# A change to a kernel

A Trainium2 kernel in raw Bass. Each change is traced through the code before it is run; then its result is given, and at the end why.

## The inputs

From the reference program:

~~~python
kernel_name = 'mk_dlrm_tower_d1_rec_r8_07d3df'
~~~

The reference program's inputs, by name, type and shape:

~~~text
dense_ctx: float32 [512, 16]
ids: int32 [512, 27]
tbl_0: float32 [1250, 128]
tbl_1: float32 [125000, 128]
tbl_2: float32 [1000, 128]
tbl_3: float32 [1000, 128]
tbl_4: float32 [12500, 128]
tbl_5: float32 [1250, 128]
tbl_6: float32 [1250, 128]
tbl_7: float32 [1250, 128]
tbl_8: float32 [12500, 128]
tbl_9: float32 [1250, 128]
tbl_10: float32 [1250, 128]
tbl_11: float32 [12500, 128]
tbl_12: float32 [1000, 128]
tbl_13: float32 [1250, 128]
tbl_14: float32 [12500, 128]
tbl_15: float32 [12500, 128]
tbl_16: float32 [1000, 128]
tbl_17: float32 [1000, 128]
tbl_18: float32 [12500, 128]
tbl_19: float32 [1000, 128]
tbl_20: float32 [12500, 128]
tbl_21: float32 [12500, 128]
tbl_22: float32 [1250, 128]
tbl_23: float32 [1250, 128]
tbl_24: float32 [1000, 128]
tbl_25: float32 [1000, 128]
tbl_26: float32 [1250, 128]
W_top1: float32 [367, 512]
b_top1: float32 [512]
W_top2: float32 [512, 256]
b_top2: float32 [256]
W_top3: float32 [256, 1]
~~~

## The kernel

This version passes the check below.

~~~python
import concourse.bass as bass
import concourse.mybir as mybir
from contextlib import ExitStack
F32 = mybir.dt.float32
F32R = mybir.dt.float32r
I32 = mybir.dt.int32
I16 = mybir.dt.int16
ALU = mybir.AluOpType
ACT = mybir.ActivationFunctionType
P = 128
BATCH, D, DENSE = 512, 128, 16
H1, H2 = 512, 256
ROWS = [1250, 125000, 1000, 1000, 12500, 1250, 1250, 1250, 12500, 1250, 1250, 12500, 1000, 1250,
        12500, 12500, 1000, 1000, 12500, 1000, 12500, 12500, 1250, 1250, 1000, 1000, 1250]
NF = len(ROWS)
BLOCKS = BATCH // P
TP = P
NS = 12
SMALL = ([f for f in range(NF) if ROWS[f] == 1000] + [f for f in range(NF) if ROWS[f] == 1250])[:NS]
BIG = [f for f in range(NF) if f not in SMALL]
ORDER = BIG + SMALL[-1:] + SMALL[:-1]
NB = len(BIG)
SLOT = [ORDER.index(f) for f in SMALL]
COLS = [slice(0, BATCH)] * (NS - 1) + [slice(2 * P, BATCH)]
WIDTH = [cols.stop - cols.start for cols in COLS]
CHUNKS = [-(-ROWS[f] // TP) for f in SMALL]
MAXCH = max(CHUNKS)
PIECES = [[(0, 2), (2, 4), (4, CHUNKS[t])] if t == 0 else [(0, 4), (4, CHUNKS[t])] if t == 1 else [(0, CHUNKS[t])]
          for t in range(NS)]
WARM = 10
PIECE0 = [sum(len(p) for p in PIECES[:t]) for t in range(NS)]
HI_OF = [[PIECE0[t] + 1 + [first <= ch < end for first, end in PIECES[t]].index(True) for ch in range(CHUNKS[t])]
         for t in range(NS)]
RUN = 4
RUNS = [[(r, min(r + RUN, b)) for a, b in PIECES[t] for r in range(a, b, RUN)] for t in range(NS)]
RUNS_DONE = [sum(len(runs) for runs in RUNS[:t + 1]) for t in range(NS)]
RUN_OF = [n for n, run in enumerate(run for t in range(NS) for run in RUNS[t]) for _ in range(*run)]
KINDS = sorted(set(CHUNKS))
DONE = [sum(CHUNKS[:t + 1]) for t in range(NS)]
BYACT = [2] * (NS - 4) + [1, 2] * 2
ACT_HOTS = [sum(BYACT[:t]) for t in range(NS)]
DVE_HOTS = [sum(CHUNKS[:t]) - ACT_HOTS[t] for t in range(NS)]
LO_CUTS = [[2, 4, 6, 8]] * 2 + [[CHUNKS[t] * (n + 1) / (CHUNKS[t] // 2 - 1) for n in range(CHUNKS[t] // 2 - 1)]
                                for t in range(2, NS)]
LOS = [[(round(a * D), round(b * D)) for a, b in zip([0] + ends, ends)] for ends in LO_CUTS]
LOS_DONE = [sum(len(los) for los in LOS[:t]) for t in range(NS)]
LOWAT = [[min(2 * n + 1, CHUNKS[t] - BYACT[t] - 1) for n in range(len(LOS[t]))] for t in range(NS)]
RAWS, SPLITS, HOTS, EBANKS = 4, 3, 16, 3
GROUP = 4
GATHERED = [NB + 1] * 2 + [NB] * 2
GROUPS = [[list(range(q, min(q + GROUP, GATHERED[c]))) for q in range(0, GATHERED[c], GROUP)]
          for c in range(BLOCKS)]
NG = len(GROUPS[0])
BEFORE = {2: (0, 0), 4: (0, 1), 5: (0, 2), 7: (0, 3), 8: (1, 0), 9: (1, 1), 10: (1, 2)}
LAST = NS - 1
EMB_USES = ([use for t in range(LAST) for use in ([BEFORE[t]] if t in BEFORE else []) + [t]]
            + [(1, 3), (2, 0), (2, 1), "z0", (2, 2), "z1", (2, 3), (3, 0), (3, 1), "z2", (3, 2), (3, 3), "z3"])
DVE_COPIES = [(2, NG - 1), (3, NG - 1)]
USE = {what: n for n, what in enumerate(EMB_USES)}
BLOCK_USES = [USE[LAST - 1] + 1] + [USE[c, NG - 1] + 1 for c in range(1, BLOCKS)]
ND = NF - 1
FOLDS = ND // 2
NPAIR = FOLDS * NF
ZW = NPAIR + DENSE
KCH = [(k, min(P, ZW - k)) for k in range(0, ZW, P)]
LANES = 32
QUADS = P // LANES
PITCH = 32
AT = [[2 * (16 * (g // 8) + (g - s) % 4 * 4 + s) + g // 4 % 2 for g in range(LANES)] for s in range(QUADS)]
SAMPLE = [s * LANES + g for e in range(P) for s in range(QUADS) for g in range(LANES) if AT[s][g] == e]
DIAGONALS = 6
GCOLS = LANES // 2 * ND
def pair_rows():
    rows = []
    for k in range(FOLDS):
        for p in range(NF):
            a, b = (p, k + 1) if p <= k else (NF - 1 - p, NF - 1 - k)
            i, j = sorted((ORDER[a], ORDER[b]))
            rows.append(j * (j - 1) // 2 + i)
    return rows + list(range(NPAIR, ZW))
def build(nc, ids, small_ids, small_tables, tables, dense, w1, b1, w2, b2, w3, out):
    ctx = ExitStack()
    with ctx:
        def sb(name, shape, dt=F32):
            return ctx.enter_context(nc.sbuf_tensor(name, shape, dt))
        def ps(name, shape):
            return ctx.enter_context(nc.psum_tensor(name, shape, F32))
        def sem(name):
            return ctx.enter_context(nc.semaphore(name))
        idx = sb("idx", [P, BLOCKS, NF], I32)
        sids = sb("sids", [TP, RAWS, BATCH], I16)
        raw = sb("raw", [TP, RAWS, MAXCH * D])
        hi = sb("hi", [TP, SPLITS, MAXCH * D], F32R)
        lo = sb("lo", [TP, SPLITS, MAXCH * D], F32R)
        hot = sb("hot", [TP, HOTS, BATCH], F32R)
        blank = sb("blank", [P, BATCH], F32R)
        square = sb("square", [TP, 2, BATCH])
        z = raw[:, 1:3, :].rearrange("p t m -> p (t m)")[:, 0:BLOCKS * ZW].rearrange("p (c k) -> p c k", k=ZW)
        dots = raw[:, 0, 0:ND * LANES].rearrange("p (j l) -> p j l", l=LANES)
        h1t = square[:, 0, :].rearrange("p (m b) -> p m b", b=P)
        negrow = sb("negrow", [TP, len(KINDS), MAXCH])
        rowid = sb("rowid", [TP, len(KINDS), MAXCH])
        ident = sb("ident", [P, P])
        upper = sb("upper", [P, FOLDS, NF])
        got = sb("got", [P, sum(GATHERED), D])
        et = sb("et", [P, BATCH // 2, PITCH, 2])
        zt = sb("zt", [P, len(KCH), P])
        h2t = sb("h2t", [P, H2 // P, P])
        y = sb("y", [1, P, BLOCKS])
        w1s = sb("w1s", [P, len(KCH), H1])
        w2s = sb("w2s", [P, H1 // P, H2])
        w3s = sb("w3s", [P, H2 // P])
        b1s = sb("b1s", [P, H1 // P])
        b2s = sb("b2s", [P, H2 // P])
        emb = [ps(f"emb{i}", [P, BATCH]) for i in range(EBANKS)]
        gram = ps("gram", [P, 2, 512])
        hid = [ps(f"hid{i}", [P, 2, 256]) for i in range(2)]
        tail = ps("tail", [P, 512])
        hid2 = [tail[:, 0:P], hid[0][:, 0, P:2 * P]]
        def group_views(c, g):
            slots = GROUPS[c][g]
            return (et[:, c * P // 2:(c + 1) * P // 2, slots[0]:slots[-1] + 1, :],
                    emb[USE[c, g] % EBANKS][:, 0:len(slots) * P].rearrange("p (q b two) -> p b q two", b=P // 2, two=2))
        def look_up_bank(t):
            return hid[1][:, :, :].rearrange("p i m -> p (i m)")[:, 0:WIDTH[t]] if t == LAST else emb[USE[t] % EBANKS][:, :]
        def uses_copied(engine, uses):
            by_dve = sum(what in DVE_COPIES for what in EMB_USES[:uses])
            zs = sum(isinstance(what, str) for what in EMB_USES[:uses])
            engine.wait_ge(emb_copied, uses - by_dve - zs)
            if by_dve:
                engine.wait_ge(emb_copied_dve, by_dve)
            if zs:
                engine.wait_ge(zt_copied, len(KCH) * zs)
        def z_lines(c):
            return z[:, c, 0:NPAIR].rearrange("p (k i) -> p k i", i=NF)
        idx_in = sem("idx_in")
        table_in = [sem(f"table_in{n}") for n in range(sum(len(p) for p in PIECES))]
        sids_in = [sem(f"sids_in{t}") for t in range(NS)]
        dense_in = sem("dense_in")
        w1_in, w2_in, vec_in = sem("w1_in"), sem("w2_in"), sem("vec_in")
        filled, consts, rows_made = sem("filled"), sem("consts"), sem("rows_made")
        gram_cleared, et_cleared, blank_made = sem("gram_cleared"), sem("et_cleared"), sem("blank_made")
        hi_made, lo_made = sem("hi_made"), sem("lo_made")
        hot_made, act_hot_made, runs_used = sem("hot_made"), sem("act_hot_made"), sem("runs_used")
        squared, warmed = sem("squared"), sem("warmed")
        emb_full, emb_copied, emb_copied_dve = sem("emb_full"), sem("emb_copied"), sem("emb_copied_dve")
        last_copied = sem("last_copied")
        gathered = [[sem(f"gathered{c}_{g}") for g in range(NG)] for c in range(BLOCKS)]
        gram_full, dots_made = sem("gram_full"), sem("dots_made")
        folded, z_made = sem("folded"), sem("z_made")
        zt_full, zt_copied = sem("zt_full"), sem("zt_copied")
        h1_full, h1_made = sem("h1_full"), sem("h1_made")
        h2_full, h2_made, h2_high_made = sem("h2_full"), sem("h2_made"), sem("h2_high_made")
        y_full, y_copied, y_out = sem("y_full"), sem("y_copied"), sem("y_out")
        block = ctx.enter_context(nc.Block())
        @block.sync
        def _(sp):
            sp.dma_start(idx[:, :, :], ids.rearrange("(p c) f -> p c f", c=BLOCKS)).then_inc(idx_in, 16)
            for t in range(NS):
                if t >= RAWS:
                    sp.wait_ge(runs_used, RUNS_DONE[t - RAWS])
                sp.dma_start(sids[:, t % RAWS, :], small_ids[t, :].partition_broadcast(TP)).then_inc(sids_in[t], 16)
                for n, (a, b) in enumerate(PIECES[t]):
                    sp.dma_start(raw[:, t % RAWS, a * D:b * D],
                                 small_tables[t][:, a * D:b * D]
                                 ).then_inc(table_in[PIECE0[t] + n], 16)
                if t == 8:
                    sp.dma_start(w1s[:, :, :], w1.rearrange("(n p) m -> p n m", p=P)).then_inc(w1_in, 16)
                    sp.dma_start(w2s[:, :, :], w2.rearrange("(k p) m -> p k m", p=P)).then_inc(w2_in, 16)
                    sp.dma_start(w3s[:, :], w3).then_inc(vec_in, 16)
                    sp.dma_start(b1s[:, :], b1).then_inc(vec_in, 16)
                    sp.dma_start(b2s[:, :], b2).then_inc(vec_in, 16)
            sp.wait_ge(runs_used, RUNS_DONE[LAST - 1])
            sp.dma_start(z[:, :, NPAIR:ZW], dense.rearrange("(p c) d -> p c d", c=BLOCKS)).then_inc(dense_in, 16)
            sp.wait_ge(y_copied, BLOCKS)
            sp.dma_start(out.rearrange("b o -> o b"), y[:, :, :].rearrange("o p c -> o (p c)")).then_inc(y_out, 16)
            sp.wait_ge(y_out, 16)
        @block.gpsimd
        def _(pool):
            for n, ch in enumerate(KINDS):
                nc.gpsimd.iota(rowid[:, n, 0:ch], pattern=[[1, ch]], base=0, channel_multiplier=ch,
                               allow_small_or_imprecise_dtypes=True).then_inc(rows_made, 1)
                nc.gpsimd.iota(negrow[:, n, 0:ch], pattern=[[-1, ch]], base=0, channel_multiplier=-ch,
                               allow_small_or_imprecise_dtypes=True).then_inc(rows_made, 1)
            nc.gpsimd.memset(ident[:, :], 0.0).then_inc(filled, 1)
            nc.gpsimd.memset(upper[:, :, :], 0.0).then_inc(filled, 1)
            pool.wait_ge(filled, 2)
            nc.gpsimd.affine_select(out=ident[:, :], in_=ident[:, :], compare_op=ALU.not_equal, fill=1.0,
                                    base=0, pattern=[[-1, P]], channel_multiplier=1).then_inc(consts, 1)
            nc.gpsimd.affine_select(out=upper[:, :, :], in_=upper[:, :, :], compare_op=ALU.is_ge, fill=1.0,
                                    base=0, pattern=[[1, FOLDS], [-1, NF]], channel_multiplier=0).then_inc(consts, 1)
            pool.wait_ge(idx_in, 16)
            for c in range(BLOCKS):
                for g, slots in enumerate(GROUPS[c]):
                    for q in slots:
                        pool.indirect_dma_start(got[:, sum(GATHERED[:c]) + q, :], None, tables[ORDER[q]][:, :],
                                                bass.IndirectOffsetOnAxis(idx[:, c, ORDER[q]:ORDER[q] + 1], 0)
                                                ).then_inc(gathered[c][g], 16)
        @block.scalar
        def _(act):
            def split_high(t):
                if t >= SPLITS:
                    act.wait_ge(runs_used, RUNS_DONE[t - SPLITS])
                for n, (a, b) in enumerate(PIECES[t]):
                    act.wait_ge(table_in[PIECE0[t] + n], 16)
                    nc.scalar.activation(hi[:, t % SPLITS, a * D:b * D], raw[:, t % RAWS, a * D:b * D],
                                         ACT.Copy).then_inc(hi_made, 1)
            def copy_small(t):
                act.wait_ge(runs_used, RUNS_DONE[t])
                pairs = slice(COLS[t].start // 2, COLS[t].stop // 2)
                nc.scalar.activation(et[:, pairs, SLOT[t], :], look_up_bank(t).rearrange("p (b two) -> p b two", two=2),
                                     ACT.Copy
                                     ).then_inc(last_copied if t == LAST else emb_copied, 1)
            def copy_group(c, g):
                act.wait_ge(emb_full, c * NG + g + 1)
                nc.scalar.activation(*group_views(c, g), ACT.Copy).then_inc(emb_copied, 1)
            def one_hots(t):
                act.wait_ge(sids_in[t], 16)
                for i in range(BYACT[t]):
                    ch, m = CHUNKS[t] - BYACT[t] + i, ACT_HOTS[t] + i
                    if m == 0:
                        act.wait_ge(warmed, 1)
                    if m >= 2:
                        act.wait_ge(act_hot_made, m - 1)
                    nc.scalar.activation(square[:, m % 2, 0:WIDTH[t]], sids[:, t % RAWS, COLS[t]], ACT.Square,
                                         bias=negrow[:, KINDS.index(CHUNKS[t]), ch:ch + 1]
                                         ).then_inc(squared, 1)
                for i in range(BYACT[t]):
                    n, m = DONE[t] - BYACT[t] + i, ACT_HOTS[t] + i
                    act.wait_ge(squared, m + 1)
                    if n >= HOTS:
                        act.wait_ge(runs_used, RUN_OF[n - HOTS] + 1)
                    nc.scalar.activation(hot[:, n % HOTS, 0:WIDTH[t]], square[:, m % 2, 0:WIDTH[t]], ACT.Relu,
                                         bias=1.0, scale=-1.0).then_inc(act_hot_made, 1)
            def fold_first(c):
                act.wait_ge(dots_made, 2 * c + 1)
                nc.scalar.activation(z_lines(c), dots[:, 0:FOLDS, 0:NF], ACT.Copy).then_inc(folded, 1)
            def relu_1(c, half):
                act.wait_ge(h1_full, 2 * c + half + 1)
                for i in range(2):
                    m = 2 * half + i
                    last = nc.scalar.activation(h1t[:, m, :], hid[half][:, i, 0:P], ACT.Relu,
                                                bias=b1s[:, m:m + 1])
                last.then_inc(h1_made, 1)
            def relu_2(c):
                act.wait_ge(h2_full, 2 * c + 1)
                nc.scalar.activation(h2t[:, 0, :], hid2[0], ACT.Relu, bias=b2s[:, 0:1]).then_inc(h2_made, 1)
            act.wait_ge(rows_made, 2 * len(KINDS))
            nc.scalar.activation(square[:, 0, 0:1], negrow[:, 0, 0:1], ACT.Square).then_inc(warmed, 1)
            split_high(0)
            one_hots(0)
            for t in range(LAST):
                split_high(t + 1)
                if t in BEFORE:
                    copy_group(*BEFORE[t])
                one_hots(t + 1)
                copy_small(t)
            act.wait_ge(vec_in, 48)
            copy_group(1, 3)
            copy_group(2, 0)
            copy_small(LAST)
            fold_first(0)
            copy_group(2, 1)
            relu_1(0, 0)
            relu_1(0, 1)
            fold_first(1)
            relu_2(0)
            copy_group(2, 2)
            relu_1(1, 0)
            relu_1(1, 1)
            fold_first(2)
            relu_2(1)
            copy_group(3, 0)
            copy_group(3, 1)
            relu_1(2, 0)
            copy_group(3, 2)
            relu_1(2, 1)
            fold_first(3)
            relu_2(2)
            relu_1(3, 0)
            relu_1(3, 1)
            relu_2(3)
        @block.vector
        def _(dve):
            nc.vector.memset(blank[:, :].bitcast(F32), 0.0).then_inc(blank_made, 1)
            nc.vector.memset(gram[:, :, :], 0.0).then_inc(gram_cleared, 1)
            nc.vector.memset(et[:, (BATCH - P) // 2:BATCH // 2, NF:PITCH, :], 0.0).then_inc(et_cleared, 1)
            dve.wait_ge(rows_made, 2 * len(KINDS))
            for t in range(NS):
                dve.wait_ge(sids_in[t], 16)
                for ch in range(CHUNKS[t] - BYACT[t]):
                    for n, (a, b) in enumerate(LOS[t]):
                        if ch == LOWAT[t][n]:
                            dve.wait_ge(hi_made, HI_OF[t][(b - 1) // D])
                            nc.vector.tensor_tensor(
                                lo[:, t % SPLITS, a:b], raw[:, t % RAWS, a:b],
                                hi[:, t % SPLITS, a:b].bitcast(F32), ALU.subtract).then_inc(lo_made, 1)
                    n = DONE[t] - CHUNKS[t] + ch
                    if n >= HOTS:
                        dve.wait_ge(runs_used, RUN_OF[n - HOTS] + 1)
                    nc.vector.tensor_scalar(hot[:, n % HOTS, 0:WIDTH[t]], sids[:, t % RAWS, COLS[t]],
                                            rowid[:, KINDS.index(CHUNKS[t]), ch:ch + 1], None,
                                            ALU.is_equal).then_inc(hot_made, 1)
            def relu_2_high(c):
                dve.wait_ge(h2_full, 2 * c + 2)
                nc.vector.tensor_scalar(h2t[:, 1, :], hid2[1], b2s[:, 1:2], 0.0, ALU.add, ALU.max
                                        ).then_inc(h2_high_made, 1)
            def copy_last_group(c):
                dve.wait_ge(emb_full, (c + 1) * NG)
                nc.vector.tensor_copy(*group_views(c, NG - 1)).then_inc(emb_copied_dve, 1)
            def copy_y(c):
                dve.wait_ge(y_full, c + 1)
                nc.vector.tensor_copy(y[:, :, c], tail[0:1, H2:H2 + P]).then_inc(y_copied, 1)
            def make_z(c):
                dve.wait_ge(gram_full, c + 1)
                if c:
                    dve.wait_ge(z_made, c)
                    dve.wait_ge(folded, c)
                for a, b in ((0, FOLDS), (FOLDS, ND)):
                    nc.vector.transpose(
                        dots[:, a:b, :].rearrange("p j (h g) -> p j h g", h=2),
                        gram[:, :, 0:GCOLS].rearrange("p h (g j) -> p j h g", j=ND)[:, a:b]
                    ).then_inc(dots_made, 1)
                dve.wait_ge(dots_made, 2 * c + 2)
                dve.wait_ge(folded, c + 1)
                nc.vector.copy_predicated(z_lines(c), upper[:, :, :].bitcast(I32),
                                          dots[:, ND - 1:FOLDS - 1:-1, NF - 1::-1]).then_inc(z_made, 1)
            def copy_zt(c):
                dve.wait_ge(zt_full, c + 1)
                zbank = emb[USE[f"z{c}"] % EBANKS]
                for n, (k, rows) in enumerate(KCH):
                    nc.vector.tensor_copy(zt[0:rows, n, :], zbank[0:rows, n * P:(n + 1) * P]).then_inc(zt_copied, 1)
            dve.wait_ge(consts, 2)
            dve.wait_ge(vec_in, 48)
            make_z(0)
            copy_zt(0)
            make_z(1)
            relu_2_high(0)
            copy_zt(1)
            copy_last_group(2)
            copy_y(0)
            make_z(2)
            relu_2_high(1)
            copy_zt(2)
            copy_y(1)
            copy_last_group(3)
            make_z(3)
            relu_2_high(2)
            copy_zt(3)
            copy_y(2)
            relu_2_high(3)
            copy_y(3)
        @block.tensor
        def _(pe):
            def look_up_run(t, run):
                a, b = RUNS[t][run]
                bank = look_up_bank(t)
                if run == 0 and t < LAST and USE[t] >= EBANKS:
                    uses_copied(pe, USE[t] - EBANKS + 1)
                pe.wait_ge(hi_made, HI_OF[t][a])
                for ch in range(a, b):
                    act_ch = ch - (CHUNKS[t] - BYACT[t])
                    if act_ch < 0:
                        pe.wait_ge(hot_made, DVE_HOTS[t] + ch + 1)
                    else:
                        pe.wait_ge(act_hot_made, ACT_HOTS[t] + act_ch + 1)
                    nc.tensor.matmul(bank, hi[:, t % SPLITS, ch * D:(ch + 1) * D],
                                     hot[:, (DONE[t] - CHUNKS[t] + ch) % HOTS, 0:WIDTH[t]],
                                     start=(ch == 0), stop=False)
                pe.wait_ge(lo_made, LOS_DONE[t] + sum(first < b * D for first, _ in LOS[t]))
                for ch in range(a, b):
                    last = nc.tensor.matmul(bank, lo[:, t % SPLITS, ch * D:(ch + 1) * D],
                                            hot[:, (DONE[t] - CHUNKS[t] + ch) % HOTS, 0:WIDTH[t]],
                                            start=False, stop=(ch == CHUNKS[t] - 1))
                last.then_inc(runs_used, 1)
            def transpose_group(c, g):
                n = USE[c, g]
                pe.wait_ge(gathered[c][g], 16 * len(GROUPS[c][g]))
                if n >= EBANKS:
                    uses_copied(pe, n - EBANKS + 1)
                for i, q in enumerate(GROUPS[c][g]):
                    last = nc.tensor.transpose(emb[n % EBANKS][:, i * P:(i + 1) * P], got[:, sum(GATHERED[:c]) + q, :],
                                               ident[:, :])
                last.then_inc(emb_full, 1)
            def enter_block(c):
                uses_copied(pe, BLOCK_USES[c])
                if c == 2:
                    pe.wait_ge(last_copied, 1)
                if c:
                    pe.wait_ge(dots_made, 2 * c)
            def diagonal_dots(c):
                enter_block(c)
                pe.wait_ge(et_cleared, 1)
                for n in range(DIAGONALS):
                    g, b = 4 * n, c * P + AT[0][4 * n]
                    nc.tensor.matmul(
                        gram[:, g // 16, g % 16 * ND:(g % 16 + QUADS) * ND],
                        et[:, b // 2:b // 2 + QUADS, :, b % 2].rearrange("p b f -> p (b f)"),
                        et[:, b // 2:b // 2 + QUADS, 1:NF, b % 2],
                        start=True, stop=True)
            def some_dots(c, quarter, diagonals=0):
                if quarter == 0 and not diagonals:
                    enter_block(c)
                for g in range(quarter * LANES // 4, (quarter + 1) * LANES // 4):
                    for s in range(QUADS):
                        if g < 4 * diagonals and g % 4 == s:
                            continue
                        b = c * P + AT[s][g]
                        last = nc.tensor.matmul(
                            gram[s * LANES:s * LANES + ND, g // 16, g % 16 * ND:(g % 16 + 1) * ND],
                            et[:, b // 2, 0:ND, b % 2], et[:, b // 2, 1:NF, b % 2], start=True, stop=True)
                if quarter == 3:
                    last.then_inc(gram_full, 1)
            def transpose_z(c):
                if c == 0:
                    pe.wait_ge(dense_in, 16)
                pe.wait_ge(z_made, c + 1)
                n = USE[f"z{c}"]
                zbank = emb[n % EBANKS]
                uses_copied(pe, n - EBANKS + 1)
                for n, (k, rows) in enumerate(KCH):
                    last = nc.tensor.transpose(zbank[0:rows, n * P:(n + 1) * P], z[:, c, k:k + rows],
                                               ident[:, :])
                last.then_inc(zt_full, 1)
            def layer_1_part(c, m):
                half, i = divmod(m, 2)
                if c and i == 0:
                    pe.wait_ge(h1_made, 2 * (c - 1) + half + 1)
                    if half == 0:
                        pe.wait_ge(h2_high_made, c)
                for n, (k, rows) in enumerate(KCH):
                    if m == 0:
                        pe.wait_ge(zt_copied, len(KCH) * c + n + 1)
                    last = nc.tensor.matmul(hid[half][:, i, 0:P], w1s[0:rows, n, m * P:(m + 1) * P],
                                            zt[0:rows, n, :], start=(n == 0), stop=(n == len(KCH) - 1))
                if i == 1:
                    last.then_inc(h1_full, 1)
            def layer_1(c, half):
                layer_1_part(c, 2 * half)
                layer_1_part(c, 2 * half + 1)
            def layer_2(c, half):
                if c and half == 0:
                    pe.wait_ge(y_copied, c)
                pe.wait_ge(h1_made, 2 * c + half + 1)
                for m in range(H2 // P):
                    for k in range(2 * half, 2 * half + 2):
                        last = nc.tensor.matmul(hid2[m], w2s[:, k, m * P:(m + 1) * P], h1t[:, k, :],
                                                start=(k == 0), stop=(k == H1 // P - 1))
                    if half == 1:
                        last.then_inc(h2_full, 1)
            def layer_3(c):
                for k in range(H2 // P):
                    pe.wait_ge((h2_made, h2_high_made)[k], c + 1)
                    last = nc.tensor.matmul(tail[0:1, H2:H2 + P], w3s[:, k:k + 1], h2t[:, k, :],
                                            start=(k == 0), stop=(k == H2 // P - 1))
                last.then_inc(y_full, 1)
            pe.wait_ge(blank_made, 1)
            for _ in range(WARM):
                nc.tensor.matmul(tail[:, :], blank[:, 0:P], blank[:, :], start=True, stop=True)
            pe.wait_ge(consts, 2)
            for t in range(LAST):
                if t in BEFORE:
                    transpose_group(*BEFORE[t])
                for run in range(len(RUNS[t])):
                    look_up_run(t, run)
            pe.wait_ge(gram_cleared, 1)
            look_up_run(LAST, 0)
            some_dots(0, 0)
            look_up_run(LAST, 1)
            some_dots(0, 1)
            transpose_group(1, 3)
            some_dots(0, 2)
            transpose_group(2, 0)
            look_up_run(LAST, 2)
            some_dots(0, 3)
            transpose_group(2, 1)
            pe.wait_ge(w1_in, 16)
            pe.wait_ge(w2_in, 16)
            pe.wait_ge(vec_in, 48)
            some_dots(1, 0)
            transpose_z(0)
            some_dots(1, 1)
            layer_1(0, 0)
            some_dots(1, 2)
            layer_1(0, 1)
            some_dots(1, 3)
            layer_2(0, 0)
            layer_2(0, 1)
            transpose_group(2, 2)
            transpose_z(1)
            layer_3(0)
            transpose_group(2, 3)
            layer_1(1, 0)
            some_dots(2, 0)
            layer_1_part(1, 2)
            some_dots(2, 1)
            layer_1_part(1, 3)
            some_dots(2, 2)
            layer_2(1, 0)
            some_dots(2, 3)
            layer_2(1, 1)
            transpose_group(3, 0)
            transpose_group(3, 1)
            transpose_z(2)
            layer_3(1)
            transpose_group(3, 2)
            layer_1(2, 0)
            layer_1_part(2, 2)
            pe.addr_align(256, max_nops=0)
            transpose_group(3, 3)
            layer_1_part(2, 3)
            diagonal_dots(3)
            for quarter in range(4):
                some_dots(3, quarter, DIAGONALS)
            layer_2(2, 0)
            layer_2(2, 1)
            transpose_z(3)
            layer_3(2)
            layer_1(3, 0)
            layer_1(3, 1)
            layer_2(3, 0)
            layer_2(3, 1)
            layer_3(3)
def kernel(**inputs):
    import numpy as np
    import concourse.bacc as bacc
    from concourse.bass_utils import run_bass_kernel_spmd
    def padded(a, rows):
        out = np.zeros((rows,) + a.shape[1:], a.dtype)
        out[:len(a)] = a
        return out
    given = {name: np.asarray(a) for name, a in inputs.items()}
    ids = given["ids"].reshape(P, BLOCKS, NF)[SAMPLE]
    arrays = {
        "ids": ids.reshape(BATCH, NF),
        "small_ids": ids.transpose(2, 1, 0).reshape(NF, BATCH)[SMALL].astype(np.int16),
        "dense": given["dense_ctx"],
        "w1": padded(given["W_top1"][pair_rows()], len(KCH) * P),
        "b1": given["b_top1"].reshape(H1 // P, P).T,
        "w2": given["W_top2"],
        "b2": given["b_top2"].reshape(H2 // P, P).T,
        "w3": given["W_top3"].reshape(H2 // P, P).T,
    }
    for f in ORDER[:GATHERED[0]]:
        arrays[f"tbl_{f}"] = given[f"tbl_{f}"]
    for t, f in enumerate(SMALL):
        arrays[f"small_{t}"] = padded(given[f"tbl_{f}"], CHUNKS[t] * TP).reshape(TP, CHUNKS[t] * D)
    arrays = {f"in_{k}": np.ascontiguousarray(a) for k, a in arrays.items()}
    nc = bacc.Bacc("TRN2", target_bir_lowering=False, num_devices=1)
    aps = {name[3:]: nc.dram_tensor(name, a.shape, mybir.dt.from_np(a.dtype), kind="ExternalInput").ap()
           for name, a in arrays.items()}
    out = nc.dram_tensor("out_y", (BATCH, 1), F32, kind="ExternalOutput").ap()
    tables = {f: aps.pop(f"tbl_{f}") for f in ORDER[:GATHERED[0]]}
    small_tables = [aps.pop(f"small_{t}") for t in range(NS)]
    build(nc, tables=tables, small_tables=small_tables, out=out, **aps)
    return run_bass_kernel_spmd(nc, [arrays], core_ids=[0]).results[0]["out_y"]
~~~

## The check

Each version is built for the chip and then run in the instruction-level simulator with its race detector on. The run must end, and the outputs must be finite and agree with the reference within bounds. A version can fail by a data race, a semaphore race, a deadlock, NaN or inf, wrong values, a read of memory that it has not written, or a refusal by the build. The simulator fills memory that was never written with NaN and refuses most reads of bytes that still belong to an earlier tile.

## Change 1, to the kernel above

~~~diff
--- before.py
+++ after.py
@@ -15,13 +15,13 @@
 NF = len(ROWS)
 BLOCKS = BATCH // P
 TP = P
-NS = 12
+NS = 11
 SMALL = ([f for f in range(NF) if ROWS[f] == 1000] + [f for f in range(NF) if ROWS[f] == 1250])[:NS]
 BIG = [f for f in range(NF) if f not in SMALL]
 ORDER = BIG + SMALL[-1:] + SMALL[:-1]
 NB = len(BIG)
 SLOT = [ORDER.index(f) for f in SMALL]
-COLS = [slice(0, BATCH)] * (NS - 1) + [slice(2 * P, BATCH)]
+COLS = [slice(0, BATCH)] * NS
 WIDTH = [cols.stop - cols.start for cols in COLS]
 CHUNKS = [-(-ROWS[f] // TP) for f in SMALL]
 MAXCH = max(CHUNKS)
@@ -37,7 +37,7 @@
 RUN_OF = [n for n, run in enumerate(run for t in range(NS) for run in RUNS[t]) for _ in range(*run)]
 KINDS = sorted(set(CHUNKS))
 DONE = [sum(CHUNKS[:t + 1]) for t in range(NS)]
-BYACT = [2] * (NS - 4) + [1, 2] * 2
+BYACT = [2] * 8 + [1, 2, 2]
 ACT_HOTS = [sum(BYACT[:t]) for t in range(NS)]
 DVE_HOTS = [sum(CHUNKS[:t]) - ACT_HOTS[t] for t in range(NS)]
 LO_CUTS = [[2, 4, 6, 8]] * 2 + [[CHUNKS[t] * (n + 1) / (CHUNKS[t] // 2 - 1) for n in range(CHUNKS[t] // 2 - 1)]
@@ -47,7 +47,7 @@
 LOWAT = [[min(2 * n + 1, CHUNKS[t] - BYACT[t] - 1) for n in range(len(LOS[t]))] for t in range(NS)]
 RAWS, SPLITS, HOTS, EBANKS = 4, 3, 16, 3
 GROUP = 4
-GATHERED = [NB + 1] * 2 + [NB] * 2
+GATHERED = [NB] * BLOCKS
 GROUPS = [[list(range(q, min(q + GROUP, GATHERED[c]))) for q in range(0, GATHERED[c], GROUP)]
           for c in range(BLOCKS)]
 NG = len(GROUPS[0])
@@ -256,9 +256,9 @@
                 one_hots(t + 1)
                 copy_small(t)
             act.wait_ge(vec_in, 48)
+            copy_small(LAST)
             copy_group(1, 3)
             copy_group(2, 0)
-            copy_small(LAST)
             fold_first(0)
             copy_group(2, 1)
             relu_1(0, 0)
@@ -384,7 +384,7 @@
                 last.then_inc(emb_full, 1)
             def enter_block(c):
                 uses_copied(pe, BLOCK_USES[c])
-                if c == 2:
+                if c == 0:
                     pe.wait_ge(last_copied, 1)
                 if c:
                     pe.wait_ge(dots_made, 2 * c)
@@ -464,14 +464,13 @@
                 for run in range(len(RUNS[t])):
                     look_up_run(t, run)
             pe.wait_ge(gram_cleared, 1)
-            look_up_run(LAST, 0)
+            for run in range(len(RUNS[LAST])):
+                look_up_run(LAST, run)
+            transpose_group(1, 3)
+            transpose_group(2, 0)
             some_dots(0, 0)
-            look_up_run(LAST, 1)
             some_dots(0, 1)
-            transpose_group(1, 3)
             some_dots(0, 2)
-            transpose_group(2, 0)
-            look_up_run(LAST, 2)
             some_dots(0, 3)
             transpose_group(2, 1)
             pe.wait_ge(w1_in, 16)
~~~

### Trace

1. The diff, hunk by hunk.
 - `NS = 11`, `COLS` all full width: fewer one-hot tables, and most lists derived from them change.
 - `BYACT = [2]*8 + [1,2,2]`: how one-hots are split between ACT and DVE.
 - `GATHERED = [NB]*BLOCKS`: gathered slots, `got`, `GROUPS`.
 - ACT: `copy_small(LAST)` moves ahead of `copy_group(1, 3)`. It touches `last_copied`, `runs_used`, `hid[1]` and `et`.
 - `enter_block`: the wait on `last_copied` moves from c == 2 to c == 0.
 - PE: all runs of LAST come first, then groups (1,3) and (2,0), then the block 0 dots.

2. Sizes. ROWS holds eight 1000s (features 2, 3, 12, 16, 17, 19, 24, 25), and the first three 1250s are features 0, 5, 6. So SMALL has 11 entries and CHUNKS = eight 8s and three 10s, 94 in all. NB = 16, so each block has four groups of four and NG = 4. BYACT has 8+3 = 11 entries, which matches. SLOT[10] = 16, the others are 17..26, and the gathered slots are 0..15. All 27 slots have a place by layout.

3. Last table's bank. `look_up_bank(10)` is `hid[1]` flattened to 2*256 = 512 columns, and WIDTH is 512. That is one 2 KiB bank. `hid[1]` is next written by layer_1(0,1), after `enter_block(0)` waited on `last_copied`. `copy_small(LAST)` waits `runs_used >= RUNS_DONE[10]`, all of whose runs are issued on PE before that wait. No cycle here.

4. LAST is now 10. Which raw slot does it use? Table t loads into `raw[:, t % RAWS]` with RAWS = 4, so table 10 is in slot 2. Before the change LAST was 11, in slot 3. Aliases of raw: `dots` is in slot 0, and `z = raw[:, 1:3, :]` takes BLOCKS*ZW elements. ND = 26, FOLDS = 13, NPAIR = 351, ZW = 367, so z spans 1468 elements. MAXCH*D = 1280, so z covers all of slot 1 and elements 0..187 of slot 2. Table 10's first two chunks share bytes with z.

5. Who writes there, and when? SP runs `sp.wait_ge(runs_used, RUNS_DONE[LAST - 1])`, now the runs of table 9, then `sp.dma_start(z[:, :, NPAIR:ZW], dense...)`. For c = 3 the columns are 3*367+351 = 1452 to 1467, which is slot 2, elements 172..187. Those bytes are part of chunk 1 of table 10.

6. Is this write ordered after table 10's readers? The readers are:
 - ACT `split_high(10)`, issued in the loop trip t = 9, reading `raw[:, 2, 0:1280]` after `table_in`.
 - DVE's subtract for t = 10. LO_CUTS are 2.5, 5, 7.5, 10, so the first range is 0:320, issued at ch = 1, and it reads elements 172..187.
 
 SP's wait is met by PE finishing table 9. PE's table 9 runs need `hi_made` for table 9, hots of table 9 from DVE, and `one_hots(9)`, which ACT issues in trip t = 8. None of them needs split_high(10) or DVE's lo of table 10, both later in their queues. Nothing else on SP waits for `hi_made`, `lo_made` or the runs of table 10. The dense DMA and the two reads are unordered.

7. Is even the table 10 load ordered before the dense DMA? SP issues the load at t = 10 after `RUNS_DONE[6]`, with `table_in` incremented on completion. SP never waits on that semaphore. The Trainium skill's DMA page says two DMAs through the same engine or queue are not ordered and only a completion semaphore orders them. PE's table 9 work needs no `table_in` of table 10. That is a write-write race on the same 16 elements per partition. In the old code the wait covered tables up to 10 and table 11 sat in slot 3, clear of z.

8. Next, EMB_USES. `for t in range(LAST)` covers 0..9, but `BEFORE` still holds `10: (1, 2)`. Groups included: (0,0..3), (1,0), (1,1). Group (1,2) is in neither loop: PE's loop and ACT's loop both run `range(LAST)`. No line looks up USE[1,2], so no KeyError stops the build. `got` slots for it are gathered but never transposed, and `et` block 1, slots 8..11 are never written. The DVE memset of `et` reaches only the last block's slots 27..31.

9. First use of that hole. USE[1,3] = 16, so BLOCK_USES[1] = 17. After copying (1,3) `emb_copied` is 17, so `some_dots(1, 0)` passes `enter_block(1)` once `dots_made >= 2`, and reads `et[:, b//2, 0:ND, b%2]`, slots 8..11 included. That is a read of unwritten memory.

10. Counts of `emb_full`. With (1,2) absent, (1,3) gives 7, (2,0) gives 8, (2,1) gives 9. `copy_group(1, 3)` waits for 8 and `copy_group(2, 0)` waits for 9, both reached. `copy_group(2, 1)` waits for 10, which needs transpose (2,2). On PE that stands behind `layer_2(0, 0)`, which waits `h1_made >= 1`. ACT issues `relu_1(0, 0)` only after `copy_group(2, 1)`. That is a deadlock, if the run gets so far.

11. Order of the faults. The dense DMA overlap comes once table 9 is finished, before table 10's lookup completes and so before any dots. The unwritten `et` read comes in block 1's dots, after block 0's. The cyclic wait comes still later, at `layer_2(0, 0)`. The race stands by the wait graph on every schedule, though a detector that needed overlap in time could miss it and leave the later two. The expected first failure is a data race on `raw` slot 2 between the dense load into z and table 10's load or readers.

Verdict before the run: it fails with a data race (chance of passing: 2 in 100).

### Result

The version read memory that it had not written, or went out of bounds.

~~~text
RuntimeError: Attempt to read data for sbuf tensor et (id: 19) accessed memory that's partially uninitialized
~~~

## Trying a fix

Steps 8 and 9 found it: `et` in the message lacks block 1's slots 8 to 11, because `10: (1, 2)` lies outside `range(LAST)`. Every group needs a key below 10, which also restores step 10's counts. Steps 5 to 7's `raw` overlap needs table 10's runs waited for.

~~~diff
--- before.py
+++ after.py
@@ -52,5 +52,5 @@
           for c in range(BLOCKS)]
 NG = len(GROUPS[0])
-BEFORE = {2: (0, 0), 4: (0, 1), 5: (0, 2), 7: (0, 3), 8: (1, 0), 9: (1, 1), 10: (1, 2)}
+BEFORE = {2: (0, 0), 4: (0, 1), 5: (0, 2), 6: (0, 3), 7: (1, 0), 8: (1, 1), 9: (1, 2)}
 LAST = NS - 1
 EMB_USES = ([use for t in range(LAST) for use in ([BEFORE[t]] if t in BEFORE else []) + [t]]
@@ -171,5 +171,5 @@
                     sp.dma_start(b1s[:, :], b1).then_inc(vec_in, 16)
                     sp.dma_start(b2s[:, :], b2).then_inc(vec_in, 16)
-            sp.wait_ge(runs_used, RUNS_DONE[LAST - 1])
+            sp.wait_ge(runs_used, RUNS_DONE[LAST])
             sp.dma_start(z[:, :, NPAIR:ZW], dense.rearrange("(p c) d -> p c d", c=BLOCKS)).then_inc(dense_in, 16)
             sp.wait_ge(y_copied, BLOCKS)
~~~

All seven early groups now come before tables 2 to 9, so `USE[1, 3]` is 17 and `emb_full` reaches 8, 9 and 10 where ACT waits. Each transpose still needs only copies that ACT issues earlier. The dense load now follows every reader of table 10, and PE needs `dense_in` only in `transpose_z(0)`, after those runs, so the longer wait closes no cycle. The remaining risk is an ordering fault later in the run that the uninitialized read hid. Chance of passing: 90 in 100.

The patched version passed the check.

The run confirms that the `et` read is gone and that the kernel ends with right values; it was not run on a chip. The patch cures the fault. The second hunk, untested alone, gives up the dense load's overlap with table 10's lookups. "Every group needs a key below 10" holds for seven groups; the rest stand in the list's tail. "Only copies that ACT issues earlier" is false: `transpose_group(2, 3)` also waits for DVE's `zt_copied`.

## Why change 1 failed

The check refuses a read of memory that was never written, a rule that comes from its description; that (1,2) has no producer comes from the code. Before the change `LAST` was 11, so `range(LAST)` reached key 10. `uses_copied` counts copies and does not name groups. On a chip those operands would be whatever SBUF held, and the cyclic wait behind them would hang the kernel (not run).

The trace in hindsight. Step 11 went wrong. Steps 8 and 9 had the true cause, and their counts recount correctly. Step 11 then ranked the dense DMA overlap ahead of it, assuming that the overlap would be reported first.

The overlap that steps 4 to 7 found recounts from the code. No race was reported before the `et` read; why is not shown. The unwritten slots are read on any schedule that reaches block 1.

The patched version waits for `RUNS_DONE[LAST]`, which closes the overlap. Step 10's deadlock also recounts, though no run reached it, and restoring (1,2) removes it.

To carry over. When a loop bound shrinks, check every dictionary keyed by the loop index for entries past the new end, and follow the buffer each lost entry filled to its first reader. When a trace finds a read that no schedule can make valid and an overlap that the waits leave unordered, both are faults to mend, whichever is reported first.
